# Attention softmax-normaliser pipeline: denominator round trip split into smaller stages, with more buffers and a longer schedule into the projection phase

A Trainium2 kernel in raw Bass, reviewed for correctness before it was run.

## The reference

~~~python
import numpy as np
import jax
import jax.numpy as jnp
def _softmax(x, axis=-1):
    return jax.nn.softmax(x, axis=axis)
def _gelu(x):
    return jax.nn.gelu(x, approximate=True)
def _silu(x):
    return jax.nn.silu(x)
def _sigmoid(x):
    return jax.nn.sigmoid(x)
def _layernorm(x, axis=-1, eps=1e-05):
    m = jnp.mean(x, axis=axis, keepdims=True)
    v = jnp.var(x, axis=axis, keepdims=True)
    return (x - m) / jnp.sqrt(v + eps)
def _scatter_add(tgt, idx, src, axis=0):
    return tgt.at[idx].add(src)
def _segment_sum(src, seg, n):
    return jax.ops.segment_sum(src, seg, n)
kernel_name = 'mk_cond_seq_d1_seqx_r2_b22e02'
def setup_inputs(seed: int=0):
    np.random.seed(seed)
    _w = jnp.asarray
    def _rec_inputs():
        import jax
        import jax.numpy as jnp
        _rk = jax.random.key(seed)
        x = 1.648e-05 + 1 * jax.random.normal(jax.random.fold_in(_rk, 1), (2, 2048, 576), jnp.float32)
        _lenS = 2048 - jax.random.randint(jax.random.fold_in(_rk, 7), (2,), 0, max(1, 2048 // 4) + 1, jnp.int32)
        _lenS2 = 2048 - jax.random.randint(jax.random.fold_in(_rk, 8), (2,), 0, max(1, 2048 // 4) + 1, jnp.int32)
        cond_1152 = 0.00914911 + 1.00357 * jax.random.normal(jax.random.fold_in(_rk, 11), (2, 576), jnp.float32)
        return (x, cond_1152)
    x, cond_1152 = _rec_inputs()
    def _L0_cond_setup():
        import jax, jax.numpy as jnp
        import numpy as np
        B, L, C = (8, 512, 576)
        H = 16
        D = C // H
        FF = int(C * 4.0)
        EPS = 1e-06
        def _layernorm(x):
            mu = jnp.mean(x, axis=-1, keepdims=True)
            var = jnp.mean(jnp.square(x - mu), axis=-1, keepdims=True)
            return (x - mu) * jax.lax.rsqrt(var + EPS)
        def _modulate(x, shift, scale):
            return x * (1.0 + scale) + shift
        def _attention(h, W_qkv, b_qkv, W_proj, b_proj):
            b, l, c = h.shape
            qkv = h @ W_qkv + b_qkv
            qkv = qkv.reshape(b, l, 3, H, D)
            q, k, v = (qkv[:, :, 0], qkv[:, :, 1], qkv[:, :, 2])
            scale = D ** (-0.5)
            scores = jnp.einsum('blhd,bmhd->bhlm', q * scale, k)
            attn = jax.nn.softmax(scores, axis=-1)
            o = jnp.einsum('bhlm,bmhd->blhd', attn, v).reshape(b, l, c)
            return o @ W_proj + b_proj
        key = jax.random.key(seed)
        ks = jax.random.split(key, 12)
        s = 0.02
        return {'x': jax.random.normal(ks[0], (B, L, C), jnp.float32), 'c': jax.random.normal(ks[1], (B, 1, C), jnp.float32), 'W_qkv': jax.random.normal(ks[2], (C, 3 * C), jnp.float32) * s, 'b_qkv': jnp.zeros((3 * C,), jnp.float32), 'W_proj': jax.random.normal(ks[3], (C, C), jnp.float32) * s, 'b_proj': jnp.zeros((C,), jnp.float32), 'W_fc1': jax.random.normal(ks[4], (C, FF), jnp.float32) * s, 'b_fc1': jnp.zeros((FF,), jnp.float32), 'W_fc2': jax.random.normal(ks[5], (FF, C), jnp.float32) * s, 'b_fc2': jnp.zeros((C,), jnp.float32), 'W_ada': jax.random.normal(ks[6], (C, 6 * C), jnp.float32) * s, 'b_ada': jnp.zeros((6 * C,), jnp.float32)}
    _L0_cond_all = _L0_cond_setup()
    _L0_cond_in = {k: v for k, v in _L0_cond_all.items() if k in ('W_qkv', 'b_qkv', 'W_proj', 'b_proj', 'W_fc1', 'b_fc1', 'W_fc2', 'b_fc2', 'W_ada', 'b_ada')}
    del _L0_cond_all
    return {'x': x, 'cond_1152': cond_1152, 'L0_cond_W_qkv': _L0_cond_in['W_qkv'], 'L0_cond_b_qkv': _L0_cond_in['b_qkv'], 'L0_cond_W_proj': _L0_cond_in['W_proj'], 'L0_cond_b_proj': _L0_cond_in['b_proj'], 'L0_cond_W_fc1': _L0_cond_in['W_fc1'], 'L0_cond_b_fc1': _L0_cond_in['b_fc1'], 'L0_cond_W_fc2': _L0_cond_in['W_fc2'], 'L0_cond_b_fc2': _L0_cond_in['b_fc2'], 'L0_cond_W_ada': _L0_cond_in['W_ada'], 'L0_cond_b_ada': _L0_cond_in['b_ada']}
def reference(x, cond_1152, L0_cond_W_qkv, L0_cond_b_qkv, L0_cond_W_proj, L0_cond_b_proj, L0_cond_W_fc1, L0_cond_b_fc1, L0_cond_W_fc2, L0_cond_b_fc2, L0_cond_W_ada, L0_cond_b_ada):
    import jax
    import jax.numpy as jnp
    def _L0_cond_ref(x, c, W_qkv, b_qkv, W_proj, b_proj, W_fc1, b_fc1, W_fc2, b_fc2, W_ada, b_ada):
        import jax, jax.numpy as jnp
        import numpy as np
        B, L, C = (8, 512, 576)
        H = 16
        D = C // H
        FF = int(C * 4.0)
        EPS = 1e-06
        def _layernorm(x):
            mu = jnp.mean(x, axis=-1, keepdims=True)
            var = jnp.mean(jnp.square(x - mu), axis=-1, keepdims=True)
            return (x - mu) * jax.lax.rsqrt(var + EPS)
        def _modulate(x, shift, scale):
            return x * (1.0 + scale) + shift
        def _attention(h, W_qkv, b_qkv, W_proj, b_proj):
            b, l, c = h.shape
            qkv = h @ W_qkv + b_qkv
            qkv = qkv.reshape(b, l, 3, H, D)
            q, k, v = (qkv[:, :, 0], qkv[:, :, 1], qkv[:, :, 2])
            scale = D ** (-0.5)
            scores = jnp.einsum('blhd,bmhd->bhlm', q * scale, k)
            attn = jax.nn.softmax(scores, axis=-1)
            o = jnp.einsum('bhlm,bmhd->blhd', attn, v).reshape(b, l, c)
            return o @ W_proj + b_proj
        ada = jax.nn.silu(c) @ W_ada + b_ada
        shift_msa, scale_msa, gate_msa, shift_mlp, scale_mlp, gate_mlp = jnp.split(ada, 6, axis=-1)
        h = _modulate(_layernorm(x), shift_msa, scale_msa)
        x = x + gate_msa * _attention(h, W_qkv, b_qkv, W_proj, b_proj)
        h = _modulate(_layernorm(x), shift_mlp, scale_mlp)
        mlp = jax.nn.gelu(h @ W_fc1 + b_fc1, approximate=True) @ W_fc2 + b_fc2
        x = x + gate_mlp * mlp
        return x
    x = _L0_cond_ref(x, cond_1152[:, None, :], L0_cond_W_qkv, L0_cond_b_qkv, L0_cond_W_proj, L0_cond_b_proj, L0_cond_W_fc1, L0_cond_b_fc1, L0_cond_W_fc2, L0_cond_b_fc2, L0_cond_W_ada, L0_cond_b_ada)
    return x
_drawn_inputs = setup_inputs
def setup_inputs(seed=0):
    import zlib
    import numpy as np
    out = dict(_drawn_inputs(seed))
    spreads = {'L0_cond_b_qkv': (0.0, 0.61),
     'L0_cond_b_proj': (0.0, 0.1),
     'L0_cond_b_fc1': (0.0, 0.426),
     'L0_cond_b_fc2': (0.0, 0.271),
     'L0_cond_b_ada': (0.0, 0.1)}
    factors = {}
    for name, (base, spread) in spreads.items():
        noise = np.random.default_rng([zlib.crc32(name.encode()), seed]).standard_normal(out[name].shape)
        drawn = base * np.exp(spread * noise) if base else spread * noise
        out[name] = jnp.asarray(drawn.astype(out[name].dtype))
    for name, factor in factors.items():
        out[name] = (out[name] * factor).astype(out[name].dtype)
    return out
~~~

## The kernel before

This version passed the check below.

Parts that the change does not touch are left out, as marked.

~~~python
from contextlib import ExitStack
import numpy as np
import concourse.bass as bass
from concourse import mybir
F = mybir.dt.float32
R = mybir.dt.float32r
ALU = mybir.AluOpType
ACT = mybir.ActivationFunctionType
AX = mybir.AxisListType
B = 2
L = 2048
C = 576
H = 16
D = 36
FF = 2304
T = B * L
EPS = 1e-6
SCALE = float(D) ** -0.5
CH = 512
NCH = T // CH
HCH = NCH // 2
KT = 5
NF = 2 * C // 128
HALF = C // 2
VW = D + 1
NH = B * H
LK = L // 2
ROWS = 46
UQ = 8
# ... lines 30 to 43 left out
class Scope:
    def __init__(self, nc, ctx, tag, top, side="left"):
        self.nc, self.ctx, self.tag, self.top, self.side = nc, ctx, tag, top, side
    def sb(self, name, shape, dt=F):
        return self.ctx.enter_context(self.nc.sbuf_tensor(f"{self.tag}_{name}", shape, dt, side=self.side))
    def ps(self, name, shape):
        return self.ctx.enter_context(self.nc.psum_tensor(f"{self.tag}_{name}", shape, F))
    def sem(self, name):
        return self.top.enter_context(self.nc.semaphore(f"{self.tag}_s_{name}"))
# ... lines 53 to 64 left out
class GatedWeights:
# ... lines 66 to 87 left out
    def gate(self, e, kt, stg, gt):
        w = stg[kt % 2]
        e.wait_ge(self.ld[kt % 2], (16, 16, 32, 32, 64)[kt])
        e.tensor_tensor(w[:, :], w[:, :], gt[:, self.b, :], ALU.mult).then_inc(self.g, 1)
    def high(self, e, kt, stg):
        e.wait_ge(self.g, kt + 1)
        e.activation(self.wh[:, kt, :] if kt < 4 else self.wm[:, :], stg[kt % 2][:, :], ACT.Copy).then_inc(self.hi, 1)
    def low(self, e, kt, stg):
        w = stg[kt % 2]
        e.wait_ge(self.hi, kt + 1)
        if kt < 4:
            e.tensor_tensor(self.wl[:, kt, :], w[:, :], self.wh[:, kt, :].bitcast(F), ALU.subtract).then_inc(self.lo, 1)
        else:
            e.tensor_tensor(self.wr[0:64, :], w[0:64, :], self.wm[0:64, :].bitcast(F), ALU.subtract).then_inc(self.lo, 1)
class Prefetch:
    def __init__(self, S, stg, gt, w, ah, al):
        self.stg, self.gt, self.w = stg, gt, w
        self.rb = S.sb("rb", [D, CH])
        self.sr = S.sb("sr", [32, 16])
        self.rc = S.sb("rc", [32, 16])
        S.sb("gap", [128, 3680])
        self.gb = S.sb("gb", [128, 2, C])
        self.oi = S.sb("oi", [128, KT, CH])
        self.x1 = S.sb("x1", [128, 4, C])
        self.ah, self.al = ah, al
        self.oc = [S.sb(f"oc{i}", [VW, 512]) for i in range(2)]
        self.s_o = S.sems("o", 2)
        self.s_bc, self.s_gb = S.sem("bc"), S.sem("gb")
        self.s_a, self.s_x, self.s_xg = S.sems("a", 2), S.sems("x", 2), S.sem("xg")
        self.s_ah, self.s_al = S.sem("ah"), S.sem("al")
        self.s_oc, self.s_sm, self.s_sr = S.sem("oc"), S.sem("sm"), S.sem("sr")
        self.s_rc, self.s_rm, self.s_rb, self.s_od = S.sem("rc"), S.sem("rm"), S.sem("rb"), S.sem("od")
    def rows(self, n):
        h, u = divmod(n, 4)
        return h % H, slice(h // H * L + u * 512, h // H * L + u * 512 + 512)
    def sums_out(self, e, n, sm):
        hd, cols = self.rows(n)
        e.wait_ge(self.s_oc, n + 1)
        e.dma_start(sm[hd:hd + 1, cols], self.oc[n % 2][D:D + 1, :]).then_inc(self.s_sm, 16)
        e.wait_ge(self.s_sm, 16 * (n + 1))
        e.dma_start(self.sr[:, :], sm[hd, cols].rearrange("(p f) -> p f", f=16)).then_inc(self.s_sr, 16)
    def invert(self, e, n):
        e.wait_ge(self.s_sr, 16 * (n + 1))
        e.reciprocal(self.rc[:, :], self.sr[:, :]).then_inc(self.s_rc, 1)
    def quotients_in(self, e, n, rm):
        hd, cols = self.rows(n)
        e.wait_ge(self.s_rc, n + 1)
        e.dma_start(rm[hd, cols].rearrange("(p f) -> p f", f=16), self.rc[:, :]).then_inc(self.s_rm, 16)
        e.wait_ge(self.s_rm, 16 * (n + 1))
        e.dma_start(self.rb[:, :], rm[hd, cols].partition_broadcast(D)).then_inc(self.s_rb, 16)
    def divide(self, e, n):
        oc = self.oc[n % 2]
        e.wait_ge(self.s_oc, n + 1)
        e.wait_ge(self.s_rb, 16 * (n + 1))
        e.tensor_tensor(oc[0:D, :], oc[0:D, :], self.rb[:, :], ALU.mult).then_inc(self.s_od, 1)
    def store(self, e, n, ot):
        hd, cols = self.rows(n)
        e.wait_ge(self.s_od, n + 1)
        e.dma_start(ot[hd * D:hd * D + D, cols], self.oc[n % 2][0:D, :]).then_inc(self.s_o[n % 2], 16)
    def load_tokens(self, e, c, oi, ot):
        cols = slice(c * CH, (c + 1) * CH)
        e.dma_start(oi[:, 0:4, :], ot[0:512, cols].rearrange("(k p) t -> p k t", p=128)).then_inc(self.s_a[c % 2], 16)
        for r in (0, 64):
            e.dma_start(oi[r:r + 64, 4, :], ot[512:C, cols]).then_inc(self.s_a[c % 2], 16)
    def load_x(self, e, c, x1, xf):
        rows = slice(c * CH, (c + 1) * CH)
        e.dma_start(x1[:, :, :], xf[rows, :].rearrange("(t p) c -> p t c", p=128)).then_inc(self.s_x[c % 2], 16)
class LastTile:
    def __init__(self, src, bias, tf, th, tl, mm, s_mm, s_tf, s_tl, s_qo):
        self.src, self.bias, self.tf, self.th, self.tl = src, bias, tf, th, tl
        self.mm, self.s_mm, self.s_tf, self.s_tl, self.s_qo = mm, s_mm, s_tf, s_tl, s_qo
# ... lines 159 to 163 left out
    def low(self, e):
        e.wait_ge(self.s_tf, NCH * NF)
        e.tensor_tensor(self.tl[:, :], self.tf, self.th[:, :].bitcast(F), ALU.subtract).then_inc(self.s_tl, 1)
    def store(self, e, qkh, qkl):
        rows, cols = slice((NF - 1) * 128, NF * 128), slice((NCH - 1) * CH, NCH * CH)
        e.wait_ge(self.s_tf, NCH * NF)
# ... lines 170 to 174 left out
class LastBlock:
    def __init__(self, op, oa, ob, oc, s_pv, s_oa, s_oc, s_o):
        self.op, self.oa, self.ob, self.oc = op, oa, ob, oc
        self.s_pv, self.s_oa, self.s_oc, self.s_o = s_pv, s_oa, s_oc, s_o
        self.n = NH * 4
    def evict_odd(self, e):
        e.wait_ge(self.s_pv, 8 * self.n)
        e.wait_ge(self.s_oc, self.n - 2)
        e.activation(self.oa[:, :], self.op[64:64 + VW, :], ACT.Copy).then_inc(self.s_oa, 1)
    def evict_even(self, e):
        e.wait_ge(self.s_pv, 8 * self.n)
        e.wait_ge(self.s_oc, self.n - 2)
        e.tensor_copy(self.ob[:, :], self.op[0:VW, :]).then_inc(self.s_oa, 1)
    def evicted(self, e):
        e.wait_ge(self.s_oa, 2 * self.n)
    def add(self, e):
        self.evicted(e)
        e.wait_ge(self.s_o, 16 * (self.n // 2 - 1))
        e.tensor_tensor(self.oc[:, :], self.oa[:, :], self.ob[:, :], ALU.add).then_inc(self.s_oc, 1)
class Ahead:
    def __init__(self, S, hh, hl, b1, new, kf):
        self.hh, self.hl, self.b1 = hh, hl, b1
        self.oi = S.sb("oi", [128, KT, CH])
        stg = self.oi[:, :, :].rearrange("p k t -> p (k t)")
        self.stg = [stg[:, i * C:(i + 1) * C] for i in range(4)]
        self.pf = [S.ps(f"pf{i}", [128, 512]) for i in range(4)]
        G = FF // 6
        self.wide = [stg[:, i * G:(i + 1) * G] for i in range(6)] + [kf[:, i * G:(i + 1) * G] for i in range(4)]
        self.wh, self.wl, self.wm, self.wr = new
        self.s_w, self.s_f1, self.s_b1, self.s_hs = S.sems("w", 4), S.sem("f1"), S.sem("b1"), S.sem("hs")
# ... lines 205 to 246 left out
def program(nc, x, cond, W_qkv, b_qkv, W_proj, b_proj, W_fc1, b_fc1, W_fc2, b_fc2, W_ada, b_ada, out):
    xf = x.rearrange("b l c -> (b l) c")
    of = out.rearrange("b l c -> (b l) c")
    def dram(name, shape):
        return nc.dram_tensor(name, shape, F, kind="Internal").ap()
    qkh = dram("qkh", [2 * C, T])
    qkl = dram("qkl", [2 * C, T])
    vd = dram("vd", [NH, 128, 16 * VW])
    ot = dram("ot", [C, T])
    sm = dram("sm", [H, T])
# ... lines 257 to 264 left out
    with ExitStack() as top:
        P = Scope(nc, top, "g", top)
# ... lines 267 to 271 left out
        with ExitStack() as late:
            with ExitStack() as both:
                Q = Scope(nc, both, "q", top)
# ... lines 275 to 286 left out
                E = Scope(nc, late, "e", top, "right")
# ... lines 288 to 290 left out
                with ExitStack() as ctx:
                    U = Scope(nc, ctx, "w", top)
                    stg, gt, w1 = [U.sb(f"stg{i}", [128, C]) for i in range(2)], U.sb("gt", [128, 2, C]), GatedWeights(U, 1)
                Z = Scope(nc, both, "z", top)
# ... lines 295 to 297 left out
                with ExitStack() as last:
                    W = Prefetch(Scope(nc, last, "w", top), stg, gt, [w0, w1], ah0, al0)
# ... lines 300 to 302 left out
                    N = Ahead(Scope(nc, late, "n", top, "right"), [hh0, ah0], [lo0, al0],
# ... lines 304 to 310 left out
def phase_qkv(nc, A, ident, adaT, eps, bq, sc, qs0, ks0, qb0, hh0, lo0, mx, gd, xf, cond, W_ada,
              b_ada, W_qkv, b_qkv, qkh, qkl, vd):
    VS = (2, 3, 4, 5)
    UN = NF + 8
# ... lines 315 to 367 left out
    V, QK = slice(2 * C, 3 * C), slice(0, 2 * C)
# ... lines 369 to 374 left out
    def high(e, kt, cols, stg, s_w, s_hi):
        e.wait_ge(s_w[kt], (2 if cols is QK else 1) * (16 if kt < 4 else 32))
        e.activation(wh[:, kt, cols] if kt < 4 else wm[:, cols], stg[kt], ACT.Copy).then_inc(s_hi, 1)
    def low(e, kt, cols, stg, s_hi, s_lo):
# ... lines 379 to 406 left out
    def sync(e):
# ... lines 408 to 434 left out
        def begin():
# ... lines 436 to 444 left out
            for kt in range(KT):
                load_w(e, kt, V, sv, s_wv)
            e.dma_start(bv[:, :], b_qkv[2 * C:3 * C].partition_broadcast(128)).then_inc(s_bv, 16)
            e.dma_start(bq[:, :], b_qkv[0:2 * C].rearrange("(f p) -> p f", p=128),
                        allow_slow_non_contiguous=True).then_inc(s_bv, 16)
# ... lines 450 to 661 left out
    def vector(e):
        def prepare(c, n):
# ... lines 664 to 671 left out
            if n == 1:
# ... lines 673 to 675 left out
                e.wait_ge(s_sd, c + 1)
                e.reciprocal(rs[:, :], sd[:, :]).then_inc(s_rs, 1)
            elif n in (2, 3):
                e.wait_ge(s_rs, c + 1)
# ... lines 680 to 701 left out
        def modulation(vi, p):
            v = VS[vi]
            if p == 3:
# ... lines 705 to 710 left out
                for j in range(2):
                    e.tensor_tensor(row[:, j * HALF:(j + 1) * HALF], sp[j][64 * j:64 * j + 2, 0:HALF],
                                    bad[:, j * HALF:(j + 1) * HALF], ALU.add).then_inc(s_row, 1)
                e.wait_ge(s_row, 3 * vi + 2)
                e.tensor_copy(row[:, C:640], row[:, 512:C]).then_inc(s_row, 1)
            elif p == 9 and v in (3, 4):
                e.wait_ge(s_tr, vi)
                e.tensor_scalar(adaT[:, v, :, :].rearrange("p k b -> p (k b)"), sp[0][:, 0:10],
                                1.0 if v == 4 else 0.0, None, ALU.add).then_inc(s_ad, 1)
        def first_modulation():
            e.wait_ge(s_am0, 1)
# ... lines 722 to 727 left out
            for v in range(2):
                e.tensor_scalar(adaT[:, v, :, :], turned[:, :, 64 * v:64 * v + 2], 1.0 if v else 0.0, None,
                                ALU.add).then_inc(s_row0, 1)
        e.memset(row[:, C:640], 0.0).then_inc(s_cz, 1)
        e.memset(eps[:, :], EPS).then_inc(s_cz, 1)
        e.memset(row0[:, :], 0.0).then_inc(s_row0, 1)
        e.wait_ge(s_sc, 1)
        e.tensor_scalar(e1[:, :, :], ex[:, :, :], 1.0, None, ALU.add).then_inc(s_sc, 1)
        e.wait_ge(s_sc, 2)
        e.reciprocal(rc[:, :, :], e1[:, :, :]).then_inc(s_sc, 1)
        e.wait_ge(s_sc, 3)
        e.wait_ge(s_ct, 1)
        e.tensor_tensor(sc[:, :, :], cT[:, :, :], rc[:, :, :], ALU.mult).then_inc(s_sc, 1)
        e.wait_ge(s_sc, 4)
        e.memset(sc[64:65, 4, :], 1.0).then_inc(s_sc, 1)
# ... lines 743 to 748 left out
        for c in range(NCH):
            for k, (kind, n) in enumerate(steps(c)):
# ... lines 751 to 772 left out
                elif kind == "v":
                    for n2 in range(2):
# ... lines 775 to 781 left out
                        e.tensor_tensor(vx[c % 2][:, n2 * H // 2:(n2 + 1) * H // 2, n, 0:D],
                                        pm[(c * UN + u) % 4][:, 0:HALF].rearrange("p (h d) -> p h d", d=D),
                                        bv[:, n2 * HALF:(n2 + 1) * HALF].rearrange("p (h d) -> p h d", d=D),
                                        ALU.add).then_inc(s_vc, 1)
                    if c == 0:
                        for kt in range(n if n < 2 else n + 1, n + 2 if n else 1):
# ... lines 788 to 868 left out
def phase_attention(nc, A, W, tile, ident, qs0, ks0, qb0, k1, mx, gd, md, W_proj, b_proj, xf, qkh, qkl, vd,
                    ot, sm, rm):
    NB = 2
    NP = 8
    G = NH * 32
    NHB = G // 2
    NBLK = G // 8
    W0 = 24
    LAST = NHB // 2 - 8
    THERE = 2 * UQ
    oa = [A.sb(f"oa{i}", [VW, 512]) for i in range(2)]
    ob = [A.sb(f"ob{i}", [VW, 512]) for i in range(2)]
    nm, nt = A.sb("nm", [128, 32]), A.sb("nt", [128, 32])
    mh, ml = A.sb("mh", [128, 32], R), A.sb("ml", [128, 32], R)
    qa, qb = [qs0, A.sb("qa1", [128, L], R)], [qb0, A.sb("qb1", [128, L], R)]
    ka, kb = [ks0[:, 0:LK], k1[:, 0:LK]], [ks0[:, LK:L], k1[:, LK:L]]
    vs = [A.sb(f"vs{i}", [128, 16, VW]) for i in range(2)]
    pt = [A.sb(f"pt{i}", [128, 1024]) for i in range(NP)]
    early = A.sb("early", [128, 512])
    oc = W.oc
    ring = [A.ps(f"st{i}", [128, 512]) for i in range(3)]
    op = A.ps("op", [128, 512])
    ring += [A.ps(f"st{i}", [128, 512]) for i in range(3, 7)]
    (s_qa, s_qb), s_m, s_v, s_o = A.sems("qk", 2), A.sems("m", NB), A.sems("v", 2), W.s_o
    s_one = A.sem("one")
    s_s, s_mx, s_nm, s_mt, s_mh = A.sem("s"), A.sem("mx"), A.sem("nm"), A.sem("mt"), A.sem("mh")
    s_cp, s_md = A.sem("cp"), A.sem("md")
    s_st, s_p, s_pv, s_oa, s_oc = A.sem("st"), A.sem("p"), A.sem("pv"), A.sem("oa"), W.s_oc
    class Step:
        pass
# ... lines 899 to 903 left out
    for hb in range(NHB + 1):
        s = Step()
        s.hb, s.last = hb, None
        s.b = hb // 2 if hb % 2 == 0 else None
        s.late = plan[-1].last if plan else 1
        s.units, s.scores = [], []
        for kind in ("mx", "st", "st", "mx"):
            if kind == "st" and hb < NHB:
                x = 4 * hb + 2 * len(s.scores)
                s.scores.append((x, use("st", x), use("st", x + 1)))
            elif kind == "mx" and todo < 32 * NH:
                m = 2 * (todo - THERE)
                s.units.append((todo, use("mx", m), use("mx", m + 1)))
                todo += 1
                if todo % UQ == 0:
                    s.last = todo // UQ - 1
        s.ready = s.b - LAST - 1 if s.b is not None and LAST < s.b <= LAST + KT else None
        s.now = hb - 1 if hb else None
        s.block = (hb - 5) // 4 if hb > 4 and hb % 4 == 1 else None
        s.summed = (hb - 7) // 4 if hb > 6 and hb % 4 == 3 and hb < NHB - 1 else None
        s.inverse = (hb - 8) // 4 if hb > 7 and hb % 4 == 0 and hb < NHB else None
        s.over = (hb - 9) // 4 if hb > 8 and hb % 4 == 1 else None
        plan.append(s)
    def bank(k):
        return ring[k % 7]
    def bank_free(e, k):
        if k > 6:
            kind, n = uses[k - 7]
            if kind == "st":
                e.wait_ge(s_p, n + 1)
            elif kind == "mx" and n % 4 == 0:
                e.wait_ge(s_cp, n // 4 + 1)
            else:
                e.wait_ge(s_mx, n if n % 4 == 1 else n + 1)
# ... lines 938 to 944 left out
    def weight(b):
        j, r = divmod(b - W0, 4) if b is not None else (-1, 0)
        return divmod(j, KT) if 0 <= j < 2 * KT and r == 0 else (None, None)
    def before(s, n):
        return None if s.b is None else s.b - n
    def sync(e):
        def load(h, rows, q, k, sem):
            i, b, hd = h % NB, h // H, h % H
            if h == 1:
                e.wait_ge(s_one, 1)
# ... lines 955 to 958 left out
            loaded(e, h - 1, sem)
            for dst, r, src, f0, n, t, w in rows(q[i], k[i], qkh, qkl, hd * D, C + hd * D, b * L):
                e.dma_start(dst[r:r + n, :].bitcast(F), src[f0:f0 + n, t:t + w]).then_inc(sem, 16)
        def load_v(h):
            if h > 1:
                e.wait_ge(s_pv, 32 * (h - 1))
            e.dma_start(vs[h % 2][:, :, :].rearrange("p k d -> p (k d)"), vd[h, :, :]).then_inc(s_v[h % 2], 16)
        def max_rows(p):
# ... lines 967 to 976 left out
        for b in range(2):
            e.dma_start(W.gt[:, b, :], gd[0, b, :].partition_broadcast(128)).then_inc(W.s_bc, 16)
            e.dma_start(W.gb[:, b, :], b_proj.partition_broadcast(128)).then_inc(W.s_bc, 16)
        tile.store(e, qkh, qkl)
        for s in plan:
            i, kt = weight(s.b)
            if i is not None:
                if i == 1 and kt < 2:
                    e.wait_ge(W.w[0].lo, KT)
                W.w[i].load(e, kt, W.stg, W_proj)
            if s.late is not None:
                max_rows(s.late)
            if s.inverse is not None:
                W.quotients_in(e, s.inverse, rm)
            if s.hb < NHB:
                h, r = divmod(s.hb, 16)
                if r == 0 and h + 1 < NH:
                    load(h + 1, rows_a, qa, ka, s_qa)
                if r == 8 and h + 1 < NH:
                    load(h + 1, rows_b, qb, kb, s_qb)
                if r == 4 and h + 1 < NH:
                    load_v(h + 1)
            if s.over is not None:
                W.store(e, s.over, ot)
            if s.block is not None:
                W.sums_out(e, s.block, sm)
            if s.b == LAST - 2:
                for i in range(2):
                    e.wait_ge(s_o[i], 16 * NBLK // 4)
                W.load_tokens(e, 0, W.oi, ot)
            elif s.b == LAST + 1:
                W.load_x(e, 0, W.x1, xf)
        e.wait_ge(s_qa, 128 * (NH - 1))
        e.wait_ge(s_qb, 128 * (NH - 1))
        for i in range(NB):
            e.wait_ge(s_m[i], 64 * (4 * NH // NB - 1 + i))
        for i in range(2):
            e.wait_ge(s_v[i], 16 * NH // 2)
        e.wait_ge(W.s_a[0], 48)
        e.wait_ge(W.s_x[0], 16)
        e.wait_ge(W.s_bc, 64)
        e.wait_ge(W.s_sr, 16 * (NBLK - 1))
        e.wait_ge(W.s_rb, 16 * (NBLK - 2))
        for w in W.w:
            w.loaded(e)
    def tensor(e):
        def score_max(n, *slots):
            h, k = divmod(n, 32)
            q, c, i = k // 2, k % 2, h % NB
            queries, keys = slice(q * 128, q * 128 + 128), slice(c * 512, c * 512 + 512)
            if k == 0:
                loaded(e, h, s_qa)
            for a in range(2):
                r = slice(64 * a, 64 * a + D)
                bank_free(e, slots[a])
# ... lines 1032 to 1046 left out
        def products(g):
# ... lines 1048 to 1052 left out
            elif j == 0:
                e.wait_ge(s_oa, 2 * blk)
            e.wait_ge(s_p, 2 * g + 2)
            for a in range(2):
                ins = e.matmul(op[64 * a:64 * a + VW, :], vs[h % 2][:, j + 8 * a, :],
                               pt[g % NP][:, a * 512:a * 512 + 512], start=j == 0, stop=j == 7)
            ins.then_inc(s_pv, 1)
        for s in plan:
            for u in s.units[0:1]:
# ... lines 1062 to 1064 left out
            for u in s.units[1:2]:
                score_max(*u)
            if s.now is not None:
                products(2 * s.now)
                products(2 * s.now + 1)
    def vector(e):
# ... lines 1071 to 1102 left out
        for s in plan:
            if s.block is not None:
                i = s.block % 2
                e.wait_ge(s_pv, 8 * (s.block + 1))
                if s.block > 1:
                    e.wait_ge(s_oc, s.block - 1)
                e.tensor_copy(oa[i][:, :], op[64:64 + VW, :]).then_inc(s_oa, 1)
                e.tensor_copy(ob[i][:, :], op[0:VW, :]).then_inc(s_oa, 1)
            if s.hb == 0:
                tile.low(e)
            for u in s.units:
                score_max(*u)
                if u[0] % UQ == UQ - 1:
                    row_max(u[0] // UQ)
            if s.summed is not None:
                W.invert(e, s.summed)
    def scalar(e):
        def first_out(n, slot, _):
# ... lines 1121 to 1125 left out
        def exps(x, k):
            g, a = divmod(x, 2)
            e.wait_ge(s_st, x + 1)
            if g >= NP and a == 0:
                e.wait_ge(s_pv, g - NP + 1)
            e.activation(pt[g % NP][:, a * 512:a * 512 + 512], bank(k)[:, :], ACT.Exp, scale=SCALE).then_inc(s_p, 1)
        for s in plan:
            if s.hb == 0:
                tile.evict(e)
            for u in s.units[0:1]:
# ... lines 1136 to 1139 left out
            i, kt = weight(before(s, 2))
            if i is not None:
                W.w[i].high(e, kt, W.stg)
            kt = plan[s.hb - 1].ready if s.hb else None
            if kt is not None:
                e.wait_ge(W.s_a[0], 48)
                e.activation(W.ah[:, kt, :], W.oi[:, kt, :], ACT.Copy).then_inc(W.s_ah, 1)
    def gpsimd(e):
# ... lines 1148 to 1160 left out
        def bias(t):
            e.wait_ge(W.s_x[0], 16)
            e.tensor_tensor(W.x1[:, t, :], W.x1[:, t, :], W.gb[:, 0, :], ALU.add).then_inc(W.s_xg, 1)
        e.memset(kb[1].bitcast(F), 1.0).then_inc(s_one, 1)
        e.wait_ge(s_one, 1)
        for w in W.w:
            w.zero(e)
        e.wait_ge(W.s_bc, 64)
        for b in range(2):
            e.tensor_tensor(W.gb[:, b, :], W.gb[:, b, :], W.gt[:, b, :], ALU.mult).then_inc(W.s_gb, 1)
        e.wait_ge(W.s_gb, 2)
        for s in plan:
            if s.over is not None:
                W.divide(e, s.over)
            if s.block is not None:
                i = s.block % 2
                e.wait_ge(s_oa, 2 * s.block + 2)
                if s.block > 1:
                    e.wait_ge(s_o[i], 16 * (s.block // 2))
                e.tensor_tensor(oc[i][:, :], oa[i][:, :], ob[i][:, :], ALU.add).then_inc(s_oc, 1)
            i, kt = weight(before(s, 1))
            if i is not None:
                W.w[i].gate(e, kt, W.stg, W.gt)
            i, kt = weight(before(s, 2))
            if i is not None:
                W.w[i].low(e, kt, W.stg)
            if s.b is not None and LAST + 2 <= s.b < LAST + 2 + KT:
                kt = s.b - LAST - 2
                if kt < 4:
                    bias(kt)
                low(kt)
    with nc.Block() as block:
        block.sync(sync)
        block.tensor(tensor)
        block.vector(vector)
        block.scalar(scalar)
        block.gpsimd(gpsimd)
    return LastBlock(op, oa[1], ob[1], oc[1], s_pv, s_oa, s_oc, s_o[1])
def phase_proj(nc, A, W, rest, first, N, ident, ks0, adaT, eps, xf, ot, sm, rm, W_fc1, b_fc1, hth, htl, hw,
               y1):
    gb = W.gb
    oi = [W.oi, N.oi]
    NR = 9
    hr = A.sb("hr", [128, NR, CH])
    x1 = [W.x1, A.sb("x11", [128, 4, C])]
    xn = A.sb("xn", [128, 4, 640])
    st = [A.sb(f"st{i}", [128, 4, 2, 6]) for i in range(2)]
    mv = [A.sb(f"mv{i}", [128, 4, 2]) for i in range(2)]
    nb = [A.sb(f"nb{i}", [128, 4]) for i in range(2)]
    sd = [A.sb(f"sd{i}", [128, 4]) for i in range(2)]
# ... lines 1211 to 1220 left out
    SPARE = NCH - 1
# ... lines 1222 to 1227 left out
    def turn2(c):
        back = [("back", c, kt) for kt in range(KT)]
        if c in (0, SPARE):
            return back + [("store", c, 0)]
        return back[:4] + [("store", c, 0)] + back[4:] + [("store", c, 1)]
    def bias(c):
        return [("bias", c, t) for t in range(4)]
# ... lines 1235 to 1256 left out
    def work():
        for c in range(NCH):
            yield ("loads", c, 0)
            places = beside(c)
            for n in range(8):
                yield ("project", c, n)
                for p in places[n]:
                    yield p
# ... lines 1265 to 1290 left out
    def sync(e):
        def load(c):
            if c > 1:
                e.wait_ge(s_al, KT * (c - 1))
            if c == HCH:
                for i in range(2):
                    e.wait_ge(W.s_o[i], 16 * 2 * NH)
            W.load_tokens(e, c, oi[c % 2], ot)
        def load_x(c):
            if c > 1:
# ... lines 1301 to 1303 left out
        load(1)
        for kind, c, n in work():
            rows = slice(c * CH, (c + 1) * CH)
            if kind == "loads":
                if c == 1:
                    e.dma_start(N.b1[:, :], b_fc1.rearrange("(f p) -> p f", p=128),
                                allow_slow_non_contiguous=True).then_inc(N.s_b1, 16)
                if c + 2 < NCH:
                    load(c + 2)
            elif kind == "load_x" and c < NCH:
                load_x(c)
            elif kind == "project" and (c, n) == (0, 0):
                W.quotients_in(e, rest.n - 2, rm)
            elif kind == "project" and (c, n) == (0, 1):
                W.sums_out(e, rest.n - 1, sm)
            elif kind == "project" and (c, n) == (0, 3):
                W.store(e, rest.n - 2, ot)
            elif kind == "project" and (c, n) == (0, 4):
                W.quotients_in(e, rest.n - 1, rm)
            elif kind == "project" and (c, n) == (0, 6):
                W.store(e, rest.n - 1, ot)
            elif kind == "project" and piece(c, n) is not None:
                first.load(e, piece(c, n), W.stg, W_fc1)
            elif kind == "project" and c == SPARE and n < 6:
                e.wait_ge(s_al, KT * NCH)
                N.load(e, n, W_fc1)
            if kind == "project" and n == 7:
                e.wait_ge(s_x1, 8 * (c + 1))
                e.dma_start(y1[rows, :].rearrange("(t p) c -> p t c", p=128), x1[c % 2][:, :, :]).then_inc(
                    s_y[c % 2], 16)
                if c == SPARE:
                    e.wait_ge(s_mm, 8 * NCH)
                    for n in range(6, 2 * KT):
                        N.load(e, n, W_fc1)
            elif kind == "store":
                if c == 0:
                    e.wait_ge(s_hl, KT)
# ... lines 1341 to 1357 left out
    def tensor(e):
        for kind, c, n in work():
# ... lines 1360 to 1367 left out
            elif kind == "fc1":
# ... lines 1369 to 1384 left out
                ins.then_inc(N.s_f1, 1)
            elif kind == "project":
                t, n2 = divmod(n, 2)
                m = 8 * c + n
# ... lines 1389 to 1392 left out
                if m == 3:
                    rest.evicted(e)
                elif m > 3:
                    e.wait_ge(s_x1, m - 3)
# ... lines 1397 to 1401 left out
    def vector(e):
        def low_h(c, n):
# ... lines 1404 to 1410 left out
            else:
                e.tensor_tensor(oh[64:128, n, :], h[64:128, :], oh[64:128, n, :].bitcast(F),
                                ALU.subtract).then_inc(s_hl, 1)
        W.invert(e, rest.n - 2)
        rest.evict_even(e)
        for kind, c, n in work():
            i = c % 2
            if kind == "project":
                m, t, cs = 8 * c + n, n // 2, slice(n % 2 * HALF, n % 2 * HALF + HALF)
                e.wait_ge(s_mm, m + 1)
                e.wait_ge(s_xg, 4 * c + t + 1)
                e.tensor_tensor(x1[c % 2][:, t, cs], pm[m % 4][:, 0:HALF], x1[c % 2][:, t, cs], ALU.add).then_inc(s_x1, 1)
                if (c, n) == (0, 3):
                    W.invert(e, rest.n - 1)
            elif kind == "stats":
                e.wait_ge(s_x1, 8 * c + 2 * n + 2)
                for g in range(2):
                    e.bn_stats(st[i][:, n, g, :], x1[c % 2][:, n, g * HALF:(g + 1) * HALF]).then_inc(s_bn, 1)
                e.wait_ge(s_bn, 8 * c + 2 * n + 2)
                e.bn_aggr(mv[i][:, n, :], st[i][:, n, :, :]).then_inc(s_st, 1)
            elif kind == "rs":
                e.wait_ge(s_sd, c + 1)
                e.reciprocal(rs[i][:, :], sd[i][:, :]).then_inc(s_rs, 1)
                e.wait_ge(s_rs, c + 1)
                if c > 1:
                    e.wait_ge(s_xn, 4 * (c - 1))
                e.scalar_tensor_tensor(nb[i][:, :], mv[i][:, :, 0], -1.0, rs[i][:, :], ALU.mult, ALU.mult).then_inc(s_nb, 1)
            elif kind == "xn" and on_vector(c, n):
                e.wait_ge(s_nb, c + 1)
                if c:
                    e.wait_ge(s_tb, KT * c)
                for a, z, d in ((0, C, 0), (512, C, C)):
                    ins = e.tensor_scalar(xn[:, n, d:d + z - a], x1[c % 2][:, n, a:z], rs[i][:, n:n + 1], nb[i][:, n:n + 1],
                                          ALU.mult, ALU.add)
                ins.then_inc(s_xn, 1)
            elif kind == "weights":
# ... lines 1447 to 1456 left out
    def scalar(e):
        def high(c, n):
# ... lines 1459 to 1462 left out
            e.activation(N.hh[c % 2][:, n, :], pt[place["back", k] % 4][:, :], ACT.Copy).then_inc(s_hh, 1)
        rest.evict_odd(e)
        for kind, c, n in work():
            i, k, b = c % 2, c * KT + n, c // HCH
            if kind == "project":
                if n > 5 and piece(c, n - 6) is not None:
                    e.wait_ge(s_mm, 8 * HCH)
                    first.high(e, piece(c, n - 6), W.stg)
                elif n < 6 and c and piece(c - 1, n + 2) is not None:
                    e.wait_ge(s_mm, 8 * HCH)
                    first.high(e, piece(c - 1, n + 2), W.stg)
# ... lines 1474 to 1504 left out
    def gpsimd(e):
        rest.add(e)
        for kind, c, n in work():
            k = c * KT + n
# ... lines 1509 to 1514 left out
                                    ALU.subtract).then_inc(s_al, 1)
                else:
                    e.wait_ge(s_al, k)
                    if c == HCH + 2:
                        e.wait_ge(first.lo, 3)
                    e.tensor_tensor(ah[c % 2][64:128, n, :], oi[c % 2][64:128, n, :], ah[c % 2][64:128, n, :].bitcast(F),
                                    ALU.subtract).then_inc(s_al, 1)
                    e.wait_ge(s_al, k + 1)
            elif kind == "bias":
                e.wait_ge(s_x[c % 2], 16 * (c // 2 + 1))
                e.tensor_tensor(x1[c % 2][:, n, :], x1[c % 2][:, n, :], gb[:, c // HCH, :], ALU.add).then_inc(s_xg, 1)
            elif kind == "project":
                if (c, n) in ((0, 2), (0, 5)):
                    W.divide(e, rest.n - (2 if n == 2 else 1))
                if n > 5 and piece(c, n - 6) is not None:
                    e.wait_ge(s_mm, 8 * HCH)
                    first.low(e, piece(c, n - 6), W.stg)
                elif n < 6 and c and piece(c - 1, n + 2) is not None:
                    e.wait_ge(s_mm, 8 * HCH)
                    first.low(e, piece(c - 1, n + 2), W.stg)
            elif kind == "weights":
                if n == 0:
                    e.wait_ge(s_mm, 8 * NCH)
                    e.wait_ge(s_xg, 4 * NCH)
                    e.wait_ge(first.lo, KT)
                hi, lo = N.split(n)
# ... lines 1541 to 1548 left out
def phase_mlp(nc, A, first, N, gd, hth, htl, hw, y1, y2, of, W_fc1, b_fc1, W_fc2, b_fc2):
    NT = FF // 2 // 128
    FH = FF // 2
    G3 = FH // 3
    NN = 2 * NCH
# ... lines 1554 to 1573 left out
    ORDER = [0, NCH - 1] + list(range(1, NCH - 1))
    s_af, s_ah, s_al, s_f2, s_ug, s_y = (A.sem("af"), A.sem("ah"), A.sem("al"), A.sem("f2"),
                                               A.sem("ug"), A.sem("y"))
    DONE = 5
# ... lines 1578 to 1606 left out
    GROUP = 6
# ... lines 1608 to 1612 left out
    WHOLE = [n for n in range(2, NN) if ORDER[n % NCH] not in (0, NCH - 1)]
# ... lines 1614 to 1624 left out
    def sync(e):
# ... lines 1626 to 1654 left out
        for b in range(2):
            e.dma_start(gt[:, b, :], gd[1, b, :].partition_broadcast(128)).then_inc(s_c, 16)
            e.dma_start(gb[:, b, :], b_fc2.partition_broadcast(128)).then_inc(s_c, 16)
        for k in range(W2[0] + 4, W1[1]):
            load_w(k)
# ... lines 1660 to 1760 left out
    def vector(e):
# ... lines 1762 to 1776 left out
        for n in range(NN):
# ... lines 1778 to 1793 left out
            for t in range(4):
                y = 4 * n + t
                for n2 in range(2):
# ... lines 1797 to 1799 left out
                    if m == 0:
                        e.wait_ge(s_c, 64)
                    e.tensor_tensor(ug[m % 2][:, :], pm[m % 4][:, 0:HALF], gt[:, b, cs], ALU.mult).then_inc(s_ug, 1)
                    e.wait_ge(s_ug, m + 1)
                    if n < NCH:
                        e.wait_ge(s_yb, y + 1)
                    else:
                        e.wait_ge(s_yi[y % 2], 16 * (y // 2 + 1))
                    e.tensor_tensor(yi[y % 2][:, cs], ug[m % 2][:, :], yi[y % 2][:, cs], ALU.add).then_inc(s_y, 1)
                    for k in pieces(n, m=2 * t + n2):
                        low(k)
# ... lines 1811 to 1844 left out
    def gpsimd(e):
        e.wait_ge(s_c, 64)
        e.wait_ge(s_al, NT)
        for b in range(2):
            e.tensor_tensor(gb[:, b, :], gb[:, b, :], gt[:, b, :], ALU.mult).then_inc(s_gb, 1)
        e.wait_ge(s_gb, 2)
        for y in range(4 * NCH):
            e.wait_ge(s_yi[y % 2], 16 * (y // 2 + 1))
            e.tensor_tensor(yi[y % 2][:, :], yi[y % 2][:, :], gb[:, ORDER[y // 4] // HCH, :], ALU.add).then_inc(s_yb, 1)
    with nc.Block() as block:
        block.sync(sync)
# ... lines 1856 to 1859 left out
_INS = ["x", "cond_1152", "L0_cond_W_qkv", "L0_cond_b_qkv", "L0_cond_W_proj", "L0_cond_b_proj", "L0_cond_W_fc1",
        "L0_cond_b_fc1", "L0_cond_W_fc2", "L0_cond_b_fc2", "L0_cond_W_ada", "L0_cond_b_ada"]
def kernel(**inputs):
# ... lines 1863 to 1866 left out
    for name in _INS:
        a = np.ascontiguousarray(inputs[name])
        arrays[f"in_{name}"] = a
        args.append(nc.dram_tensor(f"in_{name}", a.shape, mybir.dt.from_np(a.dtype), kind="ExternalInput").ap())
    args.append(nc.dram_tensor("out_0", (B, L, C), F, kind="ExternalOutput").ap())
# ... lines 1872 to 1875 left out
~~~

## The change

The softmax denominators of each 512-query block go to DRAM, come back spread over 32 partitions, are inverted, and return as a broadcast that scales the block. The change splits each paired out-and-back transfer into separately scheduled halves, so that the sync queue does not stall on a DRAM round trip. To give each block more time in flight, it keeps four output blocks and two copies of the sums and quotient tiles. The last blocks now drain during the first two chunks of the projection phase, and the filler allocation shrinks so that the total footprint stays the same.

~~~diff
--- before.py
+++ after.py
@@ -101,17 +101,17 @@
             e.tensor_tensor(self.wr[0:64, :], w[0:64, :], self.wm[0:64, :].bitcast(F), ALU.subtract).then_inc(self.lo, 1)
 class Prefetch:
     def __init__(self, S, stg, gt, w, ah, al):
         self.stg, self.gt, self.w = stg, gt, w
-        self.rb = S.sb("rb", [D, CH])
-        self.sr = S.sb("sr", [32, 16])
+        self.rb = [S.sb(f"rb{i}", [D, CH]) for i in range(2)]
+        self.sr = [S.sb(f"sr{i}", [32, 16]) for i in range(2)]
         self.rc = S.sb("rc", [32, 16])
-        S.sb("gap", [128, 3680])
+        S.sb("gap", [128, 4224 - 2 * CH - 3 * 16 - 2 * CH])
         self.gb = S.sb("gb", [128, 2, C])
         self.oi = S.sb("oi", [128, KT, CH])
         self.x1 = S.sb("x1", [128, 4, C])
         self.ah, self.al = ah, al
-        self.oc = [S.sb(f"oc{i}", [VW, 512]) for i in range(2)]
+        self.oc = [S.sb(f"oc{i}", [VW, 512]) for i in range(4)]
         self.s_o = S.sems("o", 2)
         self.s_bc, self.s_gb = S.sem("bc"), S.sem("gb")
         self.s_a, self.s_x, self.s_xg = S.sems("a", 2), S.sems("x", 2), S.sem("xg")
         self.s_ah, self.s_al = S.sem("ah"), S.sem("al")
@@ -122,29 +122,35 @@
         return h % H, slice(h // H * L + u * 512, h // H * L + u * 512 + 512)
     def sums_out(self, e, n, sm):
         hd, cols = self.rows(n)
         e.wait_ge(self.s_oc, n + 1)
-        e.dma_start(sm[hd:hd + 1, cols], self.oc[n % 2][D:D + 1, :]).then_inc(self.s_sm, 16)
+        e.dma_start(sm[hd:hd + 1, cols], self.oc[n % 4][D:D + 1, :]).then_inc(self.s_sm, 16)
+    def sums_in(self, e, n, sm):
+        hd, cols = self.rows(n)
         e.wait_ge(self.s_sm, 16 * (n + 1))
-        e.dma_start(self.sr[:, :], sm[hd, cols].rearrange("(p f) -> p f", f=16)).then_inc(self.s_sr, 16)
+        e.dma_start(self.sr[n % 2][:, :], sm[hd, cols].rearrange("(p f) -> p f", f=16)).then_inc(self.s_sr, 16)
     def invert(self, e, n):
         e.wait_ge(self.s_sr, 16 * (n + 1))
-        e.reciprocal(self.rc[:, :], self.sr[:, :]).then_inc(self.s_rc, 1)
-    def quotients_in(self, e, n, rm):
+        if n:
+            e.wait_ge(self.s_rm, 16 * n)
+        e.reciprocal(self.rc[:, :], self.sr[n % 2][:, :]).then_inc(self.s_rc, 1)
+    def inverse_out(self, e, n, rm):
         hd, cols = self.rows(n)
         e.wait_ge(self.s_rc, n + 1)
         e.dma_start(rm[hd, cols].rearrange("(p f) -> p f", f=16), self.rc[:, :]).then_inc(self.s_rm, 16)
+    def inverse_in(self, e, n, rm):
+        hd, cols = self.rows(n)
         e.wait_ge(self.s_rm, 16 * (n + 1))
-        e.dma_start(self.rb[:, :], rm[hd, cols].partition_broadcast(D)).then_inc(self.s_rb, 16)
+        e.dma_start(self.rb[n % 2][:, :], rm[hd, cols].partition_broadcast(D)).then_inc(self.s_rb, 16)
     def divide(self, e, n):
-        oc = self.oc[n % 2]
+        oc = self.oc[n % 4]
         e.wait_ge(self.s_oc, n + 1)
         e.wait_ge(self.s_rb, 16 * (n + 1))
-        e.tensor_tensor(oc[0:D, :], oc[0:D, :], self.rb[:, :], ALU.mult).then_inc(self.s_od, 1)
+        e.tensor_tensor(oc[0:D, :], oc[0:D, :], self.rb[n % 2][:, :], ALU.mult).then_inc(self.s_od, 1)
     def store(self, e, n, ot):
         hd, cols = self.rows(n)
         e.wait_ge(self.s_od, n + 1)
-        e.dma_start(ot[hd * D:hd * D + D, cols], self.oc[n % 2][0:D, :]).then_inc(self.s_o[n % 2], 16)
+        e.dma_start(ot[hd * D:hd * D + D, cols], self.oc[n % 4][0:D, :]).then_inc(self.s_o[n % 2], 16)
     def load_tokens(self, e, c, oi, ot):
         cols = slice(c * CH, (c + 1) * CH)
         e.dma_start(oi[:, 0:4, :], ot[0:512, cols].rearrange("(k p) t -> p k t", p=128)).then_inc(self.s_a[c % 2], 16)
         for r in (0, 64):
@@ -188,9 +194,9 @@
     def evicted(self, e):
         e.wait_ge(self.s_oa, 2 * self.n)
     def add(self, e):
         self.evicted(e)
-        e.wait_ge(self.s_o, 16 * (self.n // 2 - 1))
+        e.wait_ge(self.s_o, 16 * (self.n // 2 - 2))
         e.tensor_tensor(self.oc[:, :], self.oa[:, :], self.ob[:, :], ALU.add).then_inc(self.s_oc, 1)
 class Ahead:
     def __init__(self, S, hh, hl, b1, new, kf):
         self.hh, self.hl, self.b1 = hh, hl, b1
@@ -919,11 +925,14 @@
                     s.last = todo // UQ - 1
         s.ready = s.b - LAST - 1 if s.b is not None and LAST < s.b <= LAST + KT else None
         s.now = hb - 1 if hb else None
         s.block = (hb - 5) // 4 if hb > 4 and hb % 4 == 1 else None
-        s.summed = (hb - 7) // 4 if hb > 6 and hb % 4 == 3 and hb < NHB - 1 else None
-        s.inverse = (hb - 8) // 4 if hb > 7 and hb % 4 == 0 and hb < NHB else None
-        s.over = (hb - 9) // 4 if hb > 8 and hb % 4 == 1 else None
+        s.sums = (hb - 7) // 4 if hb > 6 and hb % 4 == 3 else None
+        s.summed = (hb - 11) // 4 if hb > 10 and hb % 4 == 3 else None
+        s.inverse = (hb - 12) // 4 if hb > 11 and hb % 4 == 0 else None
+        s.inverted = (hb - 14) // 4 if hb > 13 and hb % 4 == 2 else None
+        s.divide = (hb - 16) // 4 if hb > 15 and hb % 4 == 0 else None
+        s.over = (hb - 17) // 4 if hb > 16 and hb % 4 == 1 else None
         plan.append(s)
     def bank(k):
         return ring[k % 7]
     def bank_free(e, k):
@@ -986,9 +995,9 @@
                 W.w[i].load(e, kt, W.stg, W_proj)
             if s.late is not None:
                 max_rows(s.late)
             if s.inverse is not None:
-                W.quotients_in(e, s.inverse, rm)
+                W.inverse_out(e, s.inverse, rm)
             if s.hb < NHB:
                 h, r = divmod(s.hb, 16)
                 if r == 0 and h + 1 < NH:
                     load(h + 1, rows_a, qa, ka, s_qa)
@@ -999,8 +1008,12 @@
             if s.over is not None:
                 W.store(e, s.over, ot)
             if s.block is not None:
                 W.sums_out(e, s.block, sm)
+            if s.sums is not None:
+                W.sums_in(e, s.sums, sm)
+            if s.inverted is not None:
+                W.inverse_in(e, s.inverted, rm)
             if s.b == LAST - 2:
                 for i in range(2):
                     e.wait_ge(s_o[i], 16 * NBLK // 4)
                 W.load_tokens(e, 0, W.oi, ot)
@@ -1015,9 +1028,9 @@
         e.wait_ge(W.s_a[0], 48)
         e.wait_ge(W.s_x[0], 16)
         e.wait_ge(W.s_bc, 64)
         e.wait_ge(W.s_sr, 16 * (NBLK - 1))
-        e.wait_ge(W.s_rb, 16 * (NBLK - 2))
+        e.wait_ge(W.s_rb, 16 * (NBLK - 3))
         for w in W.w:
             w.loaded(e)
     def tensor(e):
         def score_max(n, *slots):
@@ -1169,16 +1182,16 @@
         for b in range(2):
             e.tensor_tensor(W.gb[:, b, :], W.gb[:, b, :], W.gt[:, b, :], ALU.mult).then_inc(W.s_gb, 1)
         e.wait_ge(W.s_gb, 2)
         for s in plan:
-            if s.over is not None:
-                W.divide(e, s.over)
+            if s.divide is not None:
+                W.divide(e, s.divide)
             if s.block is not None:
                 i = s.block % 2
                 e.wait_ge(s_oa, 2 * s.block + 2)
-                if s.block > 1:
-                    e.wait_ge(s_o[i], 16 * (s.block // 2))
-                e.tensor_tensor(oc[i][:, :], oa[i][:, :], ob[i][:, :], ALU.add).then_inc(s_oc, 1)
+                if s.block > 3:
+                    e.wait_ge(s_o[i], 16 * (s.block // 2 - 1))
+                e.tensor_tensor(oc[s.block % 4][:, :], oa[i][:, :], ob[i][:, :], ALU.add).then_inc(s_oc, 1)
             i, kt = weight(before(s, 1))
             if i is not None:
                 W.w[i].gate(e, kt, W.stg, W.gt)
             i, kt = weight(before(s, 2))
@@ -1194,9 +1207,9 @@
         block.tensor(tensor)
         block.vector(vector)
         block.scalar(scalar)
         block.gpsimd(gpsimd)
-    return LastBlock(op, oa[1], ob[1], oc[1], s_pv, s_oa, s_oc, s_o[1])
+    return LastBlock(op, oa[1], ob[1], oc[3], s_pv, s_oa, s_oc, s_o[1])
 def phase_proj(nc, A, W, rest, first, N, ident, ks0, adaT, eps, xf, ot, sm, rm, W_fc1, b_fc1, hth, htl, hw,
                y1):
     gb = W.gb
     oi = [W.oi, N.oi]
@@ -1312,16 +1325,26 @@
                     load(c + 2)
             elif kind == "load_x" and c < NCH:
                 load_x(c)
             elif kind == "project" and (c, n) == (0, 0):
-                W.quotients_in(e, rest.n - 2, rm)
+                W.store(e, rest.n - 4, ot)
+                W.inverse_in(e, rest.n - 3, rm)
             elif kind == "project" and (c, n) == (0, 1):
+                W.inverse_out(e, rest.n - 2, rm)
+            elif kind == "project" and (c, n) == (0, 2):
                 W.sums_out(e, rest.n - 1, sm)
             elif kind == "project" and (c, n) == (0, 3):
+                W.inverse_in(e, rest.n - 2, rm)
+            elif kind == "project" and (c, n) == (0, 4):
+                W.sums_in(e, rest.n - 1, sm)
+                W.store(e, rest.n - 3, ot)
+            elif kind == "project" and (c, n) == (1, 0):
+                W.inverse_out(e, rest.n - 1, rm)
+            elif kind == "project" and (c, n) == (1, 1):
                 W.store(e, rest.n - 2, ot)
-            elif kind == "project" and (c, n) == (0, 4):
-                W.quotients_in(e, rest.n - 1, rm)
-            elif kind == "project" and (c, n) == (0, 6):
+            elif kind == "project" and (c, n) == (1, 2):
+                W.inverse_in(e, rest.n - 1, rm)
+            elif kind == "project" and (c, n) == (1, 5):
                 W.store(e, rest.n - 1, ot)
             elif kind == "project" and piece(c, n) is not None:
                 first.load(e, piece(c, n), W.stg, W_fc1)
             elif kind == "project" and c == SPARE and n < 6:
@@ -1419,9 +1442,9 @@
                 m, t, cs = 8 * c + n, n // 2, slice(n % 2 * HALF, n % 2 * HALF + HALF)
                 e.wait_ge(s_mm, m + 1)
                 e.wait_ge(s_xg, 4 * c + t + 1)
                 e.tensor_tensor(x1[c % 2][:, t, cs], pm[m % 4][:, 0:HALF], x1[c % 2][:, t, cs], ALU.add).then_inc(s_x1, 1)
-                if (c, n) == (0, 3):
+                if (c, n) == (0, 6):
                     W.invert(e, rest.n - 1)
             elif kind == "stats":
                 e.wait_ge(s_x1, 8 * c + 2 * n + 2)
                 for g in range(2):
@@ -1523,10 +1546,10 @@
             elif kind == "bias":
                 e.wait_ge(s_x[c % 2], 16 * (c // 2 + 1))
                 e.tensor_tensor(x1[c % 2][:, n, :], x1[c % 2][:, n, :], gb[:, c // HCH, :], ALU.add).then_inc(s_xg, 1)
             elif kind == "project":
-                if (c, n) in ((0, 2), (0, 5)):
-                    W.divide(e, rest.n - (2 if n == 2 else 1))
+                if (c, n) in ((0, 3), (0, 5), (1, 4)):
+                    W.divide(e, rest.n - (1 if c else 3 if n == 3 else 2))
                 if n > 5 and piece(c, n - 6) is not None:
                     e.wait_ge(s_mm, 8 * HCH)
                     first.low(e, piece(c, n - 6), W.stg)
                 elif n < 6 and c and piece(c - 1, n + 2) is not None:
~~~

## The check

The check is the build for the chip, then a run in the instruction-level simulator with its race detector on. The run must end, and the outputs must be finite and agree with the reference within bounds. The ways it can end:

A. it passes
B. a data race: two accesses to the same memory (SBUF, PSUM or DRAM) that nothing orders, a PSUM bank conflict among them
C. a semaphore race: a wait that different increments can meet, or an increment or clear that is not ordered with a wait and can change what the wait sees
D. deadlock or hang: instructions wait on each other for ever, whether the build finds the cycle, the simulator stops, or the run times out
E. NaN or inf turns up in an output or on the way
F. wrong values: finite, but they differ from the reference by more than the check allows
G. a read of memory that was never written or still holds another tile's data, or an access out of bounds
H. the build refuses the kernel: no space, an operand or instruction that the hardware rules do not allow, or a check of the builder such as low-precision accumulation
I. the chip stops the program with an error

## The review, before the run

**Trip counts.** NH=32, NHB=512, NBLK=128, and the plan has steps hb=0..512.
- Attention does `block` 0..126, `sums` 0..126 (hb=4n+7), `summed` 0..125 (4n+11) and `inverse` 0..125 (4n+12).
- It also does `inverted` 0..124 (4n+14), `divide` 0..124 (4n+16) and `over` 0..123 (4n+17).
- The closing waits `16 * (NBLK - 1)` on `s_sr` and `16 * (NBLK - 3)` on `s_rb` match 127 and 125 transfers.
- Projection completes the rest: the evictions and the add of block 127, `sums_out` and `sums_in` 127, stores 124..127, `inverse_in` 125..127, `inverse_out` 126 and 127, inverts 126 and 127, divides 125..127. Nothing is missing or doubled.

**oc, four slots.** Add b needs store b-4. `16 * (s.block // 2 - 1)` counts exactly the same-parity stores through b-4. Divide b-2 follows add b on GpSimd, so store b-2 cannot help to meet that wait. `LastBlock` uses `oc[3]`, and 62 odd stores end at block 123. Safe.

**rc.** The new `e.wait_ge(self.s_rm, 16 * n)` protects `rc` from the outgoing DMA. Transfers on `s_rm` stay serial, because `inverse_out(n+1)` waits for invert n+1. Safe.

**sr and rb bytes.** `sums_in(n)` overwrites the tile read by invert n-2. `inverse_out(n-2)` at 4n+4 already waited on `s_rc`. `inverse_in(n)` follows `store(n-2)`, which waited for divide n-2. The data buffers are ordered.

**s_sm.** `sums_in(n)` waits before `sums_out(n+1)` is issued. Serial and safe.

**s_sr: the doubtful place.** The tile was doubled but the semaphore stayed single.
- `sums_in(n)` is issued at 4n+7 and `sums_in(n+1)` at 4n+11. The only consumer of transfer n inside the loop is invert n, on Vector at 4n+11.
- Between the two issues, sync waits for `s_rc >= n` (invert n-1), `s_od >= n-1`, `s_oc >= n+2`, `s_rm >= 16n` and `s_sm >= 16(n+2)`.
- The `s_oc` path reaches back only to Vector's eviction at 4n+9, which precedes invert n. The first sync wait that shows that invert n has passed is in `inverse_out(n)` at 4n+12, one step after `sums_in(n+1)` is issued.
- So with n=0, as far as the waits listed here show, transfers 0 and 1 may both be in flight while Vector waits for `s_sr >= 16`. If so, increments of either could meet it.
- The Trainium skill's DMA page says a DMA's 16 increments arrive from independent engines, that completion is not FIFO per issuer, and that each in-flight slot needs its own semaphore.
- The old code was serial: `quotients_in(n)` waited on `s_rc` before `sums_out(n+1)`.
- Elsewhere the kernel splits `s_o`, `s_a`, `s_x` and `s_v` by parity and puts `loaded(e, h - 1, sem)` ahead of each head's load.

**s_rb in projection.** In attention, `store(n)` at 4n+17 orders `inverse_in(n)` before `inverse_in(n+1)` at 4n+18. In projection, `inverse_in(125)` is at (0,0) and `inverse_in(126)` at (0,3), but `store(125)` comes only at (0,4). Divide 125's wait for 16*126 can therefore be met by either transfer. This is the same defect again.

**Deadlock.** Invert 127 at Vector (0,6) needs `sums_in(127)` at sync (0,4). Divide 127 at (1,4) needs `inverse_in` at (1,2). `store(127)` at (1,5) precedes the chunk-4 load that wants all stores. No cycle found. The new (1,n) branches precede `piece`, but its conversions wait for `s_mm >= 8 * HCH`, so pieces belong to later chunks.

**Space.** Old: 544+3680+1024 (`oc`). New: 1072+2128+2048. The total is unchanged, but `gb`, `oi` and `x1` move down by 1024 elements. The reason for the gap is not visible, so a small overlap risk remains.

**Numerics.** Same operations on the same values. With the usual timing the results would be right, so a value comparison alone would not show the fault.

Least trust: `s_sr` shared by `sums_in(n)` and `sums_in(n+1)`.

A 0.19, B 0.09, C 0.63, D 0.03, E 0.01, F 0.02, G 0.01, H 0.02, I 0.00

Forecast: C.

## The result

The version failed with a semaphore race.

~~~text
SemaphoreRace: Pool (I-38447) waits for semaphore $189 w_s_rb >= 2016, which can be met by SP (I-36221) (incremented it to 2016) and also by SP (I-36228) (incremented it to 2032): on hardware the wait may pass after either.
~~~

## The repair

A later version passed the same check. Against the failing version:

~~~diff
--- before.py
+++ after.py
@@ -1327,22 +1327,22 @@
                 load_x(c)
             elif kind == "project" and (c, n) == (0, 0):
                 W.store(e, rest.n - 4, ot)
                 W.inverse_in(e, rest.n - 3, rm)
             elif kind == "project" and (c, n) == (0, 1):
                 W.inverse_out(e, rest.n - 2, rm)
             elif kind == "project" and (c, n) == (0, 2):
                 W.sums_out(e, rest.n - 1, sm)
             elif kind == "project" and (c, n) == (0, 3):
+                W.sums_in(e, rest.n - 1, sm)
+            elif kind == "project" and (c, n) == (0, 4):
+                W.store(e, rest.n - 3, ot)
                 W.inverse_in(e, rest.n - 2, rm)
-            elif kind == "project" and (c, n) == (0, 4):
-                W.sums_in(e, rest.n - 1, sm)
-                W.store(e, rest.n - 3, ot)
             elif kind == "project" and (c, n) == (1, 0):
                 W.inverse_out(e, rest.n - 1, rm)
             elif kind == "project" and (c, n) == (1, 1):
                 W.store(e, rest.n - 2, ot)
             elif kind == "project" and (c, n) == (1, 2):
                 W.inverse_in(e, rest.n - 1, rm)
             elif kind == "project" and (c, n) == (1, 5):
                 W.store(e, rest.n - 1, ot)
             elif kind == "project" and piece(c, n) is not None:
@@ -1541,19 +1541,19 @@
                     if c == HCH + 2:
                         e.wait_ge(first.lo, 3)
                     e.tensor_tensor(ah[c % 2][64:128, n, :], oi[c % 2][64:128, n, :], ah[c % 2][64:128, n, :].bitcast(F),
                                     ALU.subtract).then_inc(s_al, 1)
                     e.wait_ge(s_al, k + 1)
             elif kind == "bias":
                 e.wait_ge(s_x[c % 2], 16 * (c // 2 + 1))
                 e.tensor_tensor(x1[c % 2][:, n, :], x1[c % 2][:, n, :], gb[:, c // HCH, :], ALU.add).then_inc(s_xg, 1)
             elif kind == "project":
-                if (c, n) in ((0, 3), (0, 5), (1, 4)):
+                if (c, n) in ((0, 3), (0, 7), (1, 4)):
                     W.divide(e, rest.n - (1 if c else 3 if n == 3 else 2))
                 if n > 5 and piece(c, n - 6) is not None:
                     e.wait_ge(s_mm, 8 * HCH)
                     first.low(e, piece(c, n - 6), W.stg)
                 elif n < 6 and c and piece(c - 1, n + 2) is not None:
                     e.wait_ge(s_mm, 8 * HCH)
                     first.low(e, piece(c - 1, n + 2), W.stg)
             elif kind == "weights":
                 if n == 0:
~~~

## Which parts matter

Each of these was run through the same check:

- only the part of the repair at lines 1336 to 1339 (from `W.inverse_in(e, rest.n - 2, rm)`) of the failing version: passed the check
- only the part of the repair at lines 1550 to 1550 (from `if (c, n) in ((0, 3), (0, 5), (1, 4)):`) of the failing version: failed with a semaphore race, as before

## Why

**The fault.** `s_rb` counts every broadcast of quotients into `rb`, and either of two broadcasts could raise it to what a wait meant for the first asks.

The arithmetic matches the message.
- Attention issues `inverse_in` for blocks 0 to 124. Its closing wait, `e.wait_ge(W.s_rb, 16 * (NBLK - 3))`, leaves the count at 2000.
- `rest.n` is 128. `W.inverse_in(e, rest.n - 3, rm)` at (0, 0) is block 125 and raises the count to 2016.
- `W.inverse_in(e, rest.n - 2, rm)` at (0, 3) is block 126 and raises it to 2032.
- `divide` waits for `16 * (n + 1)`. For block 125, on Pool at (0, 3), that is 2016, the value in the message.

Between the two broadcasts, the lines shown have sync make these waits:
- `s_rc` for the inversion of block 126;
- `s_oc` for the last add;
- `s_rm` for the write of quotients 126.

None shows that divide 125 has passed its wait, and by the message none orders the increment of broadcast 125 before that of broadcast 126. The first that does is the `s_od` wait in `W.store(e, rest.n - 3, ot)`, at (0, 4), one place too late. So 2016 can be met by either increment. A second `rb` tile protects the bytes but not the count.

Every other visible pair has the store between. In attention, `store(n)` at step 4n+17 precedes `inverse_in(n+1)` at 4n+18. Store 124 precedes broadcast 125 at (0, 0), and store 126 at (1, 1) precedes broadcast 127 at (1, 2).

**The repair.** The hunk at lines 1336 to 1339 passes alone, so it is sufficient. It puts `W.inverse_in(e, rest.n - 2, rm)` after `W.store(e, rest.n - 3, ot)` at (0, 4). Sync now waits for `s_od >= 126`, hence for divide 125, before it issues the increment to 2032. That is a real order, so it cures the fault rather than hiding it.

The same hunk moves `sums_in` for block 127 to (0, 3). Nothing in the `s_rb` argument needs this, but moving only the broadcast is not run.

Moving divide 126 from (0, 5) to (0, 7) has nothing to do with the fault: alone it fails as before, and the other hunk passes without it.

**Not settled.** The single `s_sr`, shared by two `sr` tiles in attention, is unchanged in both passing versions. The check does not object to it. Whether left-out lines order it, or the check judges the order that this run took, is not shown.

## On a chip

The Trainium skill's DMA page reports that two DMAs in flight on one semaphore let a wait pass before the earlier one has fully landed, with stale data seen on trn2. Here that would mean divide 125 multiplying by parts of `rb[1]` that still hold block 123's quotients, giving wrong values without an error. By the code this needs broadcast 125 to be still unfinished when 126 is issued, but the `s_rm` wait at (0,3) is for a transfer on all 16 engines that sync issued after broadcast 125 on the same queue, and by the page an engine's increment lands only after its earlier writes, so this pair should not do that harm; no chip run is shown.

## The review in hindsight

The letter was right, and the review worked out the exact reported place: "Divide 125's wait for 16*126 can therefore be met by either transfer." The deciding step was to place `inverse_in(125)`, `inverse_in(126)` and `store(125)` in sync's order in the projection phase.

The flaw is the ranking. The review called `s_sr` in attention the doubtful place and least trusted, and named the `s_rb` site second, as "the same defect again". Both passing versions keep the `s_sr` lines, so the check does not confirm that suspicion.

The `s_rb` site had the stronger sign. The code puts a store between consecutive broadcasts everywhere else, and one pair breaks the pattern. Neither claim could be closed fully from the lines printed: for `s_sr`, part of sync's helper `max_rows` is left out, and for `s_rb`, part of the projection schedule behind `work()`.

## What to carry to other kernels

When a transfer is split into stages and its tile doubled, recount the semaphore too: before each issue on a shared DMA semaphore, unless the waits take the total, find a wait on the issuing engine which proves that the previous transfer's full count has arrived or that its waiter has passed.
Do this for every consecutive pair, above all in a hand-written drain that continues a loop's schedule in the next phase; here one pair in the drain lost the store that orders the others.
The run with only a divide moved failed as before: it moved divide 126, which consumes the second broadcast, and left the two issues unordered.
